# A change to a kernel

A Trainium2 kernel in raw Bass. Each change is traced through the code before it is run; then its result is given, and at the end why.

## The inputs

The reference program's inputs, by name, type and shape:

~~~text
x: float32 [4, 512, 512]
ctx_2048: float32 [4, 512, 512]
g_xattn: float32 [1]
g_ffn: float32 [1]
L0_ffn_gamma: float32 [512]
L0_ffn_beta: float32 [512]
L0_ffn_mu: float32 [512, 16, 128]
L0_ffn_scale: float32 [1]
L0_ffn_W1: float32 [16, 512, 128]
L0_ffn_b1: float32 [16, 128]
L0_ffn_W2: float32 [16, 128, 512]
L0_ffn_b2: float32 [16, 512]
~~~

## The kernel

This version passes the check below. Parts that the changes do not touch are left out, as marked.

~~~python
from contextlib import ExitStack
import concourse.bass as bass
from concourse import mybir
ALU = mybir.AluOpType
ACT = mybir.ActivationFunctionType
AX_X = mybir.AxisListType.X
F32 = mybir.dt.float32
F32R = mybir.dt.float32r
F16 = mybir.dt.float16
BF16 = mybir.dt.bfloat16
I32 = mybir.dt.int32
P = 128
# ... lines 13 to 15 left out
EXP_MASK = 0x7F800000
UNIT = 2.0 ** 13
LOGIT_ROOM = 60.0
def flamingo_block(nc, x, ctx_w, g_xattn, g_ffn, gamma, beta, mu, scale, w1, b1, w2, b2, out):
    B, N, D = x.shape
    _, E, S = mu.shape
    H = w1.shape[2]
    KD = D // P
    NT = N // P
    G = 4
    NG = E // G
    W = G * S
    assert S == P and H == P and N == 512 and D == 512 and W == 512 and NG == 4 and NT == 4 and KD == 4
    x_rows = x.rearrange("b n d -> (b n) d")
    ctx_rows = ctx_w.rearrange("b n d -> (b n) d")
# ... lines 31 to 35 left out
    with ExitStack() as es:
        def sb(name, shape, dt=F32):
            return es.enter_context(nc.sbuf_tensor(name, shape, dt))
        def sem(name):
            return es.enter_context(nc.semaphore(name))
        acc = [es.enter_context(nc.psum_tensor(f"acc{t}", [P, D], F32)) for t in range(NT)]
        ps_l = es.enter_context(nc.psum_tensor("ps_l", [P, N], F32))
        ps_zh = es.enter_context(nc.psum_tensor("ps_zh", [P, N], F32))
        ps_t = es.enter_context(nc.psum_tensor("ps_t", [P, N], F32))
        ps_y = es.enter_context(nc.psum_tensor("ps_y", [P, N], F32))
# ... lines 46 to 66 left out
        w1_max = sb("w1_max", [P, KD])
        w1_unit = sb("w1_unit", [P, 5])
# ... lines 69 to 71 left out
        work = sb("work", [P, 2, 2, D])
# ... lines 73 to 78 left out
        amax = sb("amax", [P, 2, 4])
        amax_all = sb("amax_all", [P, 2, 4])
        quant = sb("quant", [P, 2, 4])
# ... lines 82 to 95 left out
        def by_block(ap):
            return ap.rearrange("p (k c) -> p k c", c=P)
        with nc.sbuf_tensor("prod", [P, 2, D], F32) as prod:
            pass
        massT_hi = sb("massT_hi", [E, N], F32R)
        massT_lo = sb("massT_lo", [E, N], F32R)
        b2_raw, diag, ones = prod[0:E, 0, :], by_block(eT[:, 0, :]), hn[:, 0, :]
        with nc.sbuf_tensor("mu_raw", [P, KD, E * S], F32) as mu_raw, nc.sbuf_tensor("w1_raw", [P, KD, E * H], F32) as w1_raw:
# ... lines 104 to 108 left out
        eT_hi = sb("eT_hi", [P, G, N], F32R)
        eT_lo = sb("eT_lo", [P, G, N], F32R)
        h_hi = sb("h_hi", [P, G, H], F32R)
        h_lo = sb("h_lo", [P, G, H], F32R)
        z_hi = sb("z_hi", [P, N], F32R)
        z_lo = sb("z_lo", [P, N], F32R)
        last = sb("last", [P, NT, D])
        x1_dram = nc.dram_tensor("x1_dram", [B * N, D], F32, kind="Internal").ap()
        consts_in, b2_in, b1_in = sem("consts_in"), sem("b2_in"), sem("b1_in")
        mu_in = [sem(f"mu_in{i}") for i in range(KD)]
        w1_in = [sem(f"w1_in{i}") for i in range(KD)]
        w2_in = sem("w2_in")
        x_in = [sem(f"x_in{t}") for t in range(NT)]
        ctx_in = [sem(f"ctx_in{i}") for i in range(2)]
        x1_stored = [sem(f"x1_stored{t}") for t in range(NT)]
        last_in = [sem(f"last_in{t}") for t in range(NT)]
        out_written = [sem(f"out_written{t}") for t in range(NT)]
        pool_const, ones_done = sem("pool_const"), sem("ones_done")
        tanh_done, dve_small, dve_w1 = sem("tanh_done"), sem("dve_small"), sem("dve_w1")
        mu_squared, mu_summed, mu_clamped, mu_rooted = sem("mu_squared"), sem("mu_summed"), sem("mu_clamped"), sem("mu_rooted")
        mu_added = sem("mu_added")
        mu_diag, mu_spread, mu_scaled, mu_hi_done, mu_lo_done = sem("mu_diag"), sem("mu_spread"), sem("mu_scaled"), sem("mu_hi_done"), sem("mu_lo_done")
        w1_all_max, w1_hi_done, w1_lo_done = sem("w1_all_max"), sem("w1_hi_done"), sem("w1_lo_done")
        w_amax_done, w_amax_all = sem("w_amax_done"), sem("w_amax_all")
        x_var_done, x_rstd_done = sem("x_var_done"), sem("x_rstd_done")
        q_scale_done, q_scaled, q_step_done = sem("q_scale_done"), sem("q_scaled"), sem("q_step_done")
        q_done, q_turned, q_copied = sem("q_done"), sem("q_turned"), sem("q_copied")
        prod_done, prod_scaled, prod_added = sem("prod_done"), sem("prod_scaled"), sem("prod_added")
        var1_done, rstd1_done, var2_done, rstd2_done = sem("var1_done"), sem("rstd1_done"), sem("var2_done"), sem("rstd2_done")
        ln_done, affine_done, squares_done, l2_done = sem("ln_done"), sem("affine_done"), sem("squares_done"), sem("l2_done")
        rl2_done, unit_done, unit_turned, uT_hi_done, uT_lo_done = (sem("rl2_done"), sem("unit_done"), sem("unit_turned"),
                                                                    sem("uT_hi_done"), sem("uT_lo_done"))
        dve_early, dve_link, pool_early, pool_link = sem("dve_early"), sem("dve_link"), sem("pool_early"), sem("pool_link")
        w2_half, w2_split, held = sem("w2_half"), sem("w2_split"), sem("held")
        l_done, y_done, h_done, z_done, t_done, f_done = (sem("l_done"), sem("y_done"), sem("h_done"), sem("z_done"),
                                                          sem("t_done"), sem("f_done"))
        exp_done, gelu_done, y_hi_done, z_hi_done, e_hi_done = (sem("exp_done"), sem("gelu_done"), sem("y_hi_done"),
                                                                sem("z_hi_done"), sem("e_hi_done"))
        rden_done, hn_done, hb_done, h_hi_done, h_lo_done = (sem("rden_done"), sem("hn_done"), sem("hb_done"),
                                                             sem("h_hi_done"), sem("h_lo_done"))
        y_lo_done, z_lo_done, eT_hi_done, eT_lo_done = sem("y_lo_done"), sem("z_lo_done"), sem("eT_hi_done"), sem("eT_lo_done")
        e_lo_done, e_sum_done = sem("e_lo_done"), sem("e_sum_done")
        mass_sum_done, mass_turned, mass_split, zr_done = (sem("mass_sum_done"), sem("mass_turned"), sem("mass_split"),
                                                            sem("zr_done"))
        sums_done, out_ready = sem("sums_done"), sem("out_ready")
        W1_LINKS, DVE_LINKS, POOL_LINKS = KD + 5, 72, 12
        EARLY_BANKS = (ps_y, ps_l, ps_zh, ps_t)
        FIRST_Q = 3 * NT
        class Chain:
            def __init__(self, engine, semaphore, start=0):
                self.engine, self.semaphore, self.start, self.count = engine, semaphore, start, 0
            def then(self, instruction):
                self.count += 1
                instruction.then_inc(self.semaphore, 1)
                self.engine.wait_ge(self.semaphore, self.start + self.count)
# ... lines 164 to 171 left out
        def nth_product(b, t, kb):
            return b * (NT * KD) + ((t // 2) * 2 * KD + 2 * kb + t % 2)
        def banks16(bank):
            return bank[:, 0:D // 2].bitcast(BF16)
        def u_view(u, par, t):
            return u[:, :].rearrange("p (a k n) -> p a k n", a=2, k=KD)[:, bass.ds(par, 1), :, t * P:(t + 1) * P].rearrange(
                "p a k n -> p (a k) n")
        mu_squares = [flat(eT[:, :, :])] + [flat(half_of[:, k:k + 2, :]).bitcast(F32) for half_of, k in ((mu_hi, 0), (mu_hi, 2), (mu_lo, 0))]
        def z_place(j, final):
# ... lines 181 to 186 stand in the diff
        @block.sync
        def _(sp):
# ... lines 189 to 195 stand in the diff
                sp.wait_ge(prod_added, nth_product(b, t, KD - 1) + 1)
                sp.dma_start(x1_dram[bass.ds(b * N + t * P, P), :], x1[:, t, :]).then_inc(x1_stored[t], 16)
            def load_b1(n, g):
                if n is not None:
                    sp.wait_ge(hb_done, n)
                sp.dma_start(b1_bc[:, :], b1_flat[bass.ds(g * W, W)].partition_broadcast(P)).then_inc(b1_in, 16)
            def load_w2(b, *experts):
                for e in experts:
                    sp.wait_ge(w2_split, b * E + e)
                    sp.dma_start(w2_raw[:, :], w2_dram[:, e % E, :]).then_inc(w2_in, 16)
            def outputs(b):
                for t in range(NT):
                    sp.wait_ge(out_written[t], (b + 1) * 16)
                    hold(sp)
                    sp.wait_ge(x1_stored[t], b * 16 + 16)
                    sp.dma_start(last[:, t, :], x1_dram[bass.ds(b * N + t * P, P), :]).then_inc(last_in[t], 16)
                for t in range(NT):
                    sp.wait_ge(out_ready, nth(b, t) + 1)
# ... lines 214 to 232 stand in the diff
            for t in range(NT):
                store_x1(0, t)
            sp.wait_ge(unit_turned, NT)
            for t in range(NT):
                load_ctx(1, t, 2 * NT + t, True)
                sp.wait_ge(x1_stored[t], 16)
                load_x(1, t)
            with sp.Fori(0, B - 1) as b:
# ... lines 241 to 252 left out
                sp.wait_ge(unit_turned, nth(b + 1, NT - 1) + 1)
# ... lines 254 to 257 left out
                for t in range(NT):
                    sp.wait_ge(x1_stored[t], b * 16 + 32)
# ... lines 260 to 271 left out
            for t in range(NT):
                sp.wait_ge(out_written[t], 16 * B + 16)
        @block.gpsimd
        def _(pool):
            def reduce_weights(b, t):
# ... lines 277 to 279 left out
                nc.gpsimd.partition_all_reduce(amax_all[:, w, :], amax[:, w, :], P, bass.bass_isa.ReduceOp.max).then_inc(w_amax_all, 1)
# ... lines 281 to 291 left out
            def l2(b, t):
                root(b, t, 3, squares_done, 4, half[:, :], l2_done)
            def round_(n, w, link, first=False):
# ... lines 295 to 299 left out
                nc.gpsimd.tensor_tensor(q16[:, w, :], a, m, ALU.subtract).then_inc(q_done, 1)
            def add(b, t, kb):
                pool.wait_ge(prod_scaled, nth_product(b, t, kb) + 1)
                nc.gpsimd.tensor_tensor(x1[:, t, :], x1[:, t, :], prod[:, t % 2, :], ALU.add).then_inc(prod_added, 1)
            def affine(b, t, link):
                y = y_of(b, t)
                pool.wait_ge(ln_done, nth(b, t) + 1)
                link.then(nc.gpsimd.tensor_tensor(y, y, gam[:, :], ALU.mult))
                nc.gpsimd.tensor_tensor(y, y, bet[:, :], ALU.add).then_inc(affine_done, 1)
            def split_w2(b, e):
                i, s = b * E + e, e % 2
                pool.wait_ge(w2_in, i * 16 + 16)
                pool.wait_ge(f_done, i + 1)
                hold(pool)
                nc.gpsimd.tensor_scalar(w2_hi[:, s, :], w2_raw[:, :], 1.0, 1.0, ALU.mult, ALU.mult).then_inc(w2_half, 1)
                pool.wait_ge(w2_half, i + 1)
                nc.gpsimd.tensor_tensor(w2_lo[:, s, :], w2_raw[:, :], w2_hi[:, s, :].bitcast(F32), ALU.subtract).then_inc(w2_split, 1)
# ... lines 317 to 325 left out
            def add_squares(k):
                pool.wait_ge(mu_squared, k + 1)
                total.then(nc.gpsimd.tensor_tensor(mu_squares[0], mu_squares[0], mu_squares[k], ALU.add))
# ... lines 329 to 337 left out
            for kb in (0, 1):
                for i in (0, 1):
                    add(0, i, kb)
            pool.wait_ge(mu_clamped, 1)
            nc.gpsimd.tensor_tensor(mu_norm[:, 1, :], mu_norm[:, 0, :], mhalf[:, :], ALU.pow).then_inc(mu_rooted, 1)
# ... lines 343 to 350 stand in the diff
            def low_mu(k):
                pool.wait_ge(mu_hi_done, k + 1)
                nc.gpsimd.tensor_tensor(mu_lo[:, k, :], mu_raw[:, k, :], mu_hi[:, k, :], ALU.subtract).then_inc(mu_lo_done, 1)
            both(rstd1, 0)
            both(lambda b, i: add(b, i, 0), 2)
            both(lambda b, i: add(b, i, 1), 2)
            both(rstd2, 0)
# ... lines 358 to 363 stand in the diff
            both(rstd2, 2)
            low_mu(1)
            both(lambda b, i: affine(b, i, link), 2)
            low_mu(2)
            both(l2, 2)
# ... lines 369 to 371 left out
            def batch(b, aside):
                link = Chain(pool, pool_link, b * POOL_LINKS)
                n_x, n_w = b * (2 * NT) + FIRST_Q, b * (2 * NT) + (FIRST_Q + NT)
                if not aside:
                    for e in range(E):
                        split_w2(b, e)
                    return
                x_rstd(b + 1, 0)
                split_w2(b, 0)
                x_rstd(b + 1, 1)
                split_w2(b, 1)
# ... lines 383 to 398 left out
                split_w2(b, 6)
# ... lines 400 to 404 left out
                split_w2(b, 7)
# ... lines 406 to 411 left out
                split_w2(b, 8)
                affine(b + 1, 0, link)
                add(b + 1, 3, 2)
                add(b + 1, 2, 3)
# ... lines 416 to 428 stand in the diff
                split_w2(b, 10)
                split_w2(b, 11)
                reduce_weights(b + 2, 0)
                reduce_weights(b + 2, 1)
                split_w2(b, 12)
                round_(n_w, 0, link)
                round_(n_w + 1, 1, link)
                split_w2(b, 13)
                reduce_weights(b + 2, 2)
                reduce_weights(b + 2, 3)
                split_w2(b, 14)
                round_(n_w + 2, 0, link)
                round_(n_w + 3, 1, link)
                split_w2(b, 15)
                assert link.count == POOL_LINKS, link.count
            with pool.Fori(0, B - 1) as b:
                batch(b, True)
            batch(B - 1, False)
        @block.scalar
# ... lines 448 to 457 stand in the diff
                nc.scalar.activation(wT[:, :, t * P:(t + 1) * P], by_block(banks16(bank)), ACT.Copy).then_inc(q_copied, 1)
            def keep_x(n, t, bank):
                act.wait_ge(q_turned, n + 1)
                nc.scalar.activation(qT[:, t, :, :], by_block(banks16(bank)), ACT.Copy).then_inc(q_copied, 1)
            def squares(b, t):
                act.wait_ge(affine_done, nth(b, t) + 1)
                w = t % 2
                scratch = eT[:, t, :] if isinstance(b, int) else work[:, w, 1, :]
                nc.scalar.activation(scratch, y_of(b, t), ACT.Square, accum_out=norm[:, w, 3:4]).then_inc(squares_done, 1)
            def unit(b, t):
                act.wait_ge(rl2_done, nth(b, t) + 1)
                nc.scalar.activation(y_of(b, t), y_of(b, t), ACT.Copy, scale=norm[:, t % 2, 5:6]).then_inc(unit_done, 1)
            def keep_u(b, t, par, bank):
                act.wait_ge(unit_turned, nth(b, t) + 1)
                hold(act)
                nc.scalar.activation(u_view(uT_hi, par, t), by_block(bank[:, :]), ACT.Copy).then_inc(uT_hi_done, 1)
# ... lines 474 to 480 left out
            def split_y(i, j, par):
                act.wait_ge(y_done, i + j + 1)
                hold(act)
                nc.scalar.activation(y_hi[:, j, :], ps_y[:, :], ACT.Copy, scale=y_scale[:, bass.ds(par * NT + j, 1)]).then_inc(y_hi_done, 1)
            def split_e(i, j):
                act.wait_ge(t_done, i + j + 1)
                nc.scalar.activation(e_hi[:, j, :, :], ps_t[:, :].rearrange("p (t s) -> p t s", s=S), ACT.Copy).then_inc(e_hi_done, 1)
            def split_z(i, j, final):
                bank, hi, _ = z_place(j, final)
                act.wait_ge(z_done, i + j + 1)
                nc.scalar.activation(hi, bank[:, :], ACT.Copy).then_inc(z_hi_done, 1)
# ... lines 492 to 512 left out
            def batch(b, follows):
                n_x, n_w = b * (2 * NT) + FIRST_Q, b * (2 * NT) + (FIRST_Q + NT)
                this, after = b % 2, (b + 1) % 2
                def aside(g, at):
# ... lines 517 to 539 left out
                    elif at == (2, "y0"):
                        unit(b + 1, 1)
                    elif at == (2, "e0"):
                        keep_u(b + 1, 0, after, ps_y)
                    elif at == (2, "z1"):
                        keep_u(b + 1, 1, after, ps_t)
                    elif at == (2, "e1"):
                        squares(b + 1, 2)
                    elif at == (2, "x2"):
                        squares(b + 1, 3)
                    elif at == (2, "z2"):
                        unit(b + 1, 2)
# ... lines 552 to 559 stand in the diff
                    elif at == (3, "y1"):
                        keep_w(n_w, 0, ps_l)
                    elif at == (3, "e1"):
                        scale_blocks(n_w + 2, 0)
                        scale_blocks(n_w + 3, 1)
                        keep_w(n_w + 1, 1, ps_y)
                    elif at == (3, "e2"):
                        keep_w(n_w + 2, 2, ps_y)
                    elif at == (3, "e3"):
                        keep_w(n_w + 3, 3, ps_l)
                for g in range(NG):
                    group(b, g, follows or g < NG - 1, after if g == NG - 1 else this, aside)
# ... lines 572 to 574 left out
            for k in range(KD):
# ... lines 576 to 580 left out
                keep(n + 1, n % NT + 1, ps_y)
# ... lines 582 to 584 left out
            def high_w1(k):
                act.wait_ge(w1_in[k], 16)
                if k == 0:
                    act.wait_ge(dve_w1, W1_LINKS)
                nc.scalar.activation(w1_hi[:, k, :], w1_raw[:, k, :], ACT.Copy, scale=w1_unit[:, 3:4]).then_inc(w1_hi_done, 1)
            def high_mu(k):
                act.wait_ge(mu_scaled, k + 1)
                nc.scalar.activation(mu_hi[:, k, :], mu_raw[:, k, :], ACT.Copy).then_inc(mu_hi_done, 1)
# ... lines 593 to 623 stand in the diff
                batch(b, True)
            batch(B - 1, False)
        @block.vector
        def _(dve):
            def statistics(src, w, link, done):
                link.then(nc.vector.bn_stats(stat[:, w, 0:6], src))
                hold(dve)
                link.then(nc.vector.bn_aggr(stat[:, w, 6:8], stat[:, w, 0:6]))
                nc.vector.tensor_scalar(stat[:, w, 7:8], stat[:, w, 7:8], LN_EPS, None, ALU.add).then_inc(done, 1)
            def standardise(dst, src, w, col, waits, n):
                dve.wait_ge(waits, n + 1)
# ... lines 635 to 641 stand in the diff
                dve.wait_ge(w_amax_all, nth(b, t) + 1)
                link.then(nc.vector.tensor_scalar(w_dequant[:, :, t], amax_all[:, w, :], W_EPS, 1.0 / FP8_MAX, ALU.max, ALU.mult))
                nc.vector.reciprocal(quant[:, w, :], w_dequant[:, :, t]).then_inc(q_scale_done, 1)
            def x_stats(b, t, link):
                dve.wait_ge(x_in[t], b * 16 + 16)
                statistics(x1[:, t, :], t % 2, link, x_var_done)
            def x_scale(b, t, n, link, first=False):
                w = t % 2
                a = work[:, w, 0, :]
                dve.wait_ge(q_done, n - 1)
                link.then(standardise(a, x1[:, t, :], w, 0, x_rstd_done, nth(b, t)))
                link.then(nc.vector.tensor_reduce(amax[:, w, :], by_block(a), AX_X, ALU.max, apply_absolute_value=True))
                link.then(nc.vector.tensor_scalar(x_dequant[:, t, :], amax[:, w, :], ACT_EPS, 1.0 / FP8_MAX, ALU.max, ALU.mult))
                link.then(nc.vector.reciprocal(quant[:, w, :], x_dequant[:, t, :]))
                nc.vector.tensor_scalar(x_dequant[:, t, :], x_dequant[:, t, :], tgx[:, :], None, ALU.mult).then_inc(q_scale_done, 1)
            def step(n, w, link):
                a, m = work[:, w, 0, :], work[:, w, 1, :]
                dve.wait_ge(q_scaled, n + 1)
                link.then(nc.vector.tensor_scalar(m.bitcast(I32), a.bitcast(I32), EXP_MASK, None, ALU.bitwise_and))
                nc.vector.tensor_scalar(m, m, 2.0 ** -6, 1.5 * 2.0 ** 20, ALU.max, ALU.mult).then_inc(q_step_done, 1)
            def early_round(n, w, link):
# ... lines 663 to 667 left out
                nc.vector.tensor_tensor(q16[:, w, :], a, m, ALU.subtract).then_inc(q_done, 1)
            def dequants(t, link):
                link.then(nc.vector.tensor_tensor(dequant[:, t % 2, :, :], spread(x_dequant[:, t, :], NT), w_dequant[:, :, :], ALU.mult))
            def scale_product(b, t, kb, bank, first=False):
# ... lines 672 to 675 left out
                nc.vector.tensor_tensor(by_block(prod[:, w, :]), by_block(bank[:, :]), spread(dequant[:, w, kb, :]), ALU.mult).then_inc(prod_scaled, 1)
            def stats1(b, t, link):
                dve.wait_ge(prod_added, nth_product(b, t, KD - 1) + 1)
                statistics(x1[:, t, :], t % 2, link, var1_done)
            def stats2(b, t, link):
                y = y_of(b, t)
                if t >= 2 and not isinstance(b, int):
                    dve.wait_ge(unit_turned, nth(b, t) - 1)
                link.then(standardise(y, x1[:, t, :], t % 2, 1, rstd1_done, nth(b, t)))
                statistics(y, t % 2, link, var2_done)
# ... lines 686 to 688 left out
            def rl2(b, t, par, link):
                w = t % 2
                dve.wait_ge(l2_done, nth(b, t) + 1)
                link.then(nc.vector.tensor_scalar(norm[:, w, 4:5], norm[:, w, 4:5], L2_EPS, None, ALU.max))
                link.then(nc.vector.tensor_scalar(y_scale[:, bass.ds(par * NT + t, 1)], norm[:, w, 4:5], w1_unit[:, 4:5], None, ALU.mult))
                link.then(nc.vector.reciprocal(norm[:, w, 5:6], norm[:, w, 4:5]))
                nc.vector.tensor_scalar(norm[:, w, 5:6], norm[:, w, 5:6], UNIT, None, ALU.mult).then_inc(rl2_done, 1)
            def split_u(b, t, par, bank):
                dve.wait_ge(uT_hi_done, nth(b, t) + 1)
                nc.vector.tensor_tensor(u_view(uT_lo, par, t), by_block(bank[:, :]), u_view(uT_hi, par, t), ALU.subtract).then_inc(uT_lo_done, 1)
            def split_y(i, j, par):
                dve.wait_ge(y_hi_done, i + j + 1)
                nc.vector.scalar_tensor_tensor(y_lo[:, j, :], ps_y[:, :], y_scale[:, bass.ds(par * NT + j, 1)], y_hi[:, j, :].bitcast(F32),
                                               ALU.mult, ALU.subtract).then_inc(y_lo_done, 1)
# ... lines 703 to 719 left out
            def group(b, g, follows, par, aside):
# ... lines 721 to 723 left out
                nc.vector.reciprocal(rden[:, :], den[:, :]).then_inc(rden_done, 1)
                dve.wait_ge(rden_done, n)
                dve.wait_ge(h_done, n)
                nc.vector.tensor_tensor(hn[:, :, :], by_block(ps_y[:, :]), spread(rden[:, :]), ALU.mult).then_inc(hn_done, 1)
                dve.wait_ge(hn_done, n)
                dve.wait_ge(b1_in, n * 16)
                nc.vector.tensor_tensor(hn[:, :, :], hn[:, :, :], by_block(b1_bc[:, :]), ALU.add).then_inc(hb_done, 1)
# ... lines 731 to 751 left out
            def batch(b, follows):
                n_x, n_w = b * (2 * NT) + FIRST_Q, b * (2 * NT) + (FIRST_Q + NT)
                this, after = b % 2, (b + 1) % 2
                link = Chain(dve, dve_link, b * DVE_LINKS)
                def aside(g, at):
# ... lines 757 to 804 left out
                    elif at == (1, "y1"):
                        scale_product(b + 1, 2, 0, ps_l)
                    elif at == (1, "e1"):
                        stats1(b + 1, 1, link)
                        scale_product(b + 1, 3, 0, ps_y)
                    elif at == (1, "z2"):
                        scale_product(b + 1, 2, 1, ps_t)
                        stats2(b + 1, 0, link)
                    elif at == (1, "y2"):
                        scale_product(b + 1, 3, 1, ps_l)
                    elif at == (1, "e2"):
                        scale_product(b + 1, 2, 2, ps_y)
                    elif at == (1, "e3"):
                        scale_product(b + 1, 3, 2, ps_l)
                        stats2(b + 1, 1, link)
                        layernorm(b + 1, 0)
                    elif at == (2, "n"):
                        scale_product(b + 1, 2, 3, ps_zh)
                    elif at == (2, "h"):
                        scale_product(b + 1, 3, 3, ps_t)
# ... lines 825 to 850 stand in the diff
                    elif at == (3, "n"):
                        w_scale(b + 2, 0, n_w, link)
                        w_scale(b + 2, 1, n_w + 1, link)
                    elif at == (3, "z0"):
                        step(n_w, 0, link)
                        step(n_w + 1, 1, link)
                    elif at == (3, "z1"):
                        w_amax(b + 2, 2)
                        w_amax(b + 2, 3)
                    elif at == (3, "y1"):
                        w_scale(b + 2, 2, n_w + 2, link)
                        w_scale(b + 2, 3, n_w + 3, link)
                    elif at == (3, "e1"):
                        step(n_w + 2, 0, link)
                        step(n_w + 3, 1, link)
                for g in range(NG):
                    if g == NG - 1:
                        dve.wait_ge(e_sum_done, b * E + E)
                        nc.vector.tensor_copy(mass_sum[:, :, :], mass[:, bass.ds(this * NT, NT), :]).then_inc(mass_sum_done, 1)
                        nc.vector.tensor_reduce(z_row[:, :], mass[:, bass.ds(this * NT, NT), :], AX_X, ALU.add).then_inc(zr_done, 1)
                        dve.wait_ge(zr_done, b * 3 + 1)
                        nc.vector.reciprocal(z_inv[:, :], z_row[:, :]).then_inc(zr_done, 1)
                        dve.wait_ge(zr_done, b * 3 + 2)
                        nc.vector.tensor_scalar(z_inv[:, :], z_inv[:, :], tgf[:, :], None, ALU.mult).then_inc(zr_done, 1)
# ... lines 875 to 878 left out
                else:
                    dve.wait_ge(f_done, B * E + 2)
# ... lines 881 to 885 left out
            def w1_largest(k):
                dve.wait_ge(w1_in[k], 16)
                w.then(nc.vector.tensor_reduce(w1_max[:, k:k + 1], w1_raw[:, k, :], AX_X, ALU.max, apply_absolute_value=True))
# ... lines 889 to 894 left out
            def scale_mu(k):
                for i in range(NT):
                    cols = slice(i * W, (i + 1) * W)
                    ins = nc.vector.tensor_tensor(mu_raw[:, k, cols], mu_raw[:, k, cols], acc[i][:, :], ALU.mult)
                ins.then_inc(mu_scaled, 1)
# ... lines 900 to 903 left out
            def step_and_round(n):
                for i in (n, n + 1):
                    step(i, i % 2, link)
                for i in (n, n + 1):
                    early_round(i, i % 2, link)
# ... lines 909 to 915 left out
            for t in range(0, NT, 2):
# ... lines 917 to 920 left out
                step_and_round(NT + t)
            s = Chain(dve, dve_small)
            s.then(nc.vector.tensor_scalar(logit_scale[:, :], sc_in[:, :], 1.0 / (UNIT * UNIT), None, ALU.mult))
            s.then(nc.vector.tensor_reduce(shift[:, :], sc_in[:, :], AX_X, ALU.max, apply_absolute_value=True))
            s.then(nc.vector.tensor_scalar(shift[:, :], shift[:, :], LOGIT_ROOM, None, ALU.subtract))
            s.then(nc.vector.tensor_scalar(shift[:, :], shift[:, :], 0.0, -1.0, ALU.max, ALU.mult))
            dve.wait_ge(b2_in, 16)
            s.then(nc.vector.tensor_copy(b2_hi[:, :], b2_raw))
            s.then(nc.vector.tensor_tensor(b2_lo[:, :], b2_raw, b2_hi[:, :].bitcast(F32), ALU.subtract))
            dequants(0, link)
            dequants(1, link)
            products(0, 0)
            products(0, 1)
# ... lines 934 to 939 stand in the diff
                    dve.wait_ge(mu_spread, e - 3)
# ... lines 941 to 955 stand in the diff
            products(2, 0)
            both(lambda b, i: stats2(b, i, link), 0)
            products(2, 1)
            dve.wait_ge(mu_spread, E)
            scale_mu(0)
            both(layernorm, 0)
# ... lines 962 to 967 stand in the diff
            both(lambda b, i: rl2(b, i, 0, link), 0)
            both(lambda b, i: stats2(b, i, link), 2)
            low_w1(0)
            both(layernorm, 2)
            split_u(0, 0, 0, ps_t)
            split_u(0, 1, 0, ps_y)
            low_w1(1)
            low_w1(2)
            both(lambda b, i: rl2(b, i, 0, link), 2)
# ... lines 977 to 994 stand in the diff
        @block.tensor
        def _(pe):
            def three(out, terms, start=True, stop=True, check=True):
                todo = []
                for a_hi, a_lo, b_hi, b_lo in terms:
                    todo += [(a_hi, b_hi), (a_hi, b_lo), (a_lo, b_hi)]
                for n, (a, c) in enumerate(todo):
                    ins = nc.tensor.matmul(out, a, c, start=start and n == 0, stop=stop and n == len(todo) - 1,
                                           skip_group_check=not check)
                return ins
            def turn_q(n, w, bank):
                pe.wait_ge(q_done, n + 1)
                for kb in range(KD):
                    ins = nc.tensor.transpose(banks16(bank)[:, kb * P:(kb + 1) * P], q16[:, w, kb * P:(kb + 1) * P], ident16[:, :])
                ins.then_inc(q_turned, 1)
            def product(b, t, kb, bank, n_q):
                pe.wait_ge(q_copied, n_q)
                nc.tensor.matmul(bank[:, :], qT[:, t, kb, :], wT[:, kb, :], start=True, stop=True).then_inc(prod_done, 1)
            def turn_u(b, t, bank):
                pe.wait_ge(unit_done, nth(b, t) + 1)
                for kb in range(KD):
                    ins = nc.tensor.transpose(bank[:, kb * P:(kb + 1) * P], y_of(b, t)[:, kb * P:(kb + 1) * P], ident[:, :])
                ins.then_inc(unit_turned, 1)
# ... lines 1018 to 1021 left out
            def logits(i, j, g, par):
                cols = bass.ds(g * W + j * S, S)
                base = u_base(par)
                three(ps_l[:, :], [(mu_hi[:, k, cols], mu_lo[:, k, cols], uT_hi[:, bass.ds(base + k * N, N)],
                                    uT_lo[:, bass.ds(base + k * N, N)]) for k in range(KD)]).then_inc(l_done, 1)
            def project(i, j, g, par):
                cols = bass.ds(g * W, W)
                base = u_base(par)
                three(ps_y[:, :], [(uT_hi[:, bass.ds(base + (k * N + j * P), P)], uT_lo[:, bass.ds(base + (k * N + j * P), P)],
                                    w1_hi[:, k, cols], w1_lo[:, k, cols]) for k in range(KD)]).then_inc(y_done, 1)
            def turn(i, j):
                pe.wait_ge(exp_done, i + j + 1)
                for t in range(NT):
                    ins = nc.tensor.transpose(ps_t[:, t * P:(t + 1) * P], eT[:, j, t * P:(t + 1) * P], ident[:, :])
                ins.then_inc(t_done, 1)
# ... lines 1037 to 1039 left out
            def slot_pass(i, j, t, n):
                cols = slice(j * H, (j + 1) * H)
                return one(n, ps_y[:, cols], e_hi[:, j, t, :], e_lo[:, j, t, :], y_hi[:, t, cols], y_lo[:, t, cols], t == 0, t == NT - 1)
            def slots(i, j):
                pe.wait_ge(e_lo_done, i + j + 1)
                for t in range(NT):
                    for n in range(3):
                        ins = slot_pass(i, j, t, n)
                if j == G - 1:
                    ins.then_inc(h_done, 1)
# ... lines 1050 to 1058 left out
            def expand(i, j, first=False, final=False):
                pe.wait_ge(z_lo_done, i + j + 1)
                pe.wait_ge(w2_split, i + j + 1)
                for t in range(NT):
                    for n in range(3):
                        ins = expand_pass(j, t, n, first, final)
                ins.then_inc(f_done, 1)
            def expand_pass(j, t, n, first, final):
                _, hi, lo = z_place(j, final)
                rows = slice(t * P, (t + 1) * P)
                return one(n, acc[t][:, :], hi[:, rows], lo[:, rows], w2_hi[:, j % 2, :], w2_lo[:, j % 2, :], first, False, check=False)
            def batch(b, follows):
                n_x, n_w = b * (2 * NT) + FIRST_Q, b * (2 * NT) + (FIRST_Q + NT)
                this, after = b % 2, (b + 1) % 2
                plan = {
                    (0, "c1"): ("x", 0), (0, "b1"): ("x", 1), (0, "a2"): ("p", 0, 0), (0, "c2"): ("p", 1, 0), (0, "b2"): ("p", 0, 1),
                    (0, "c3"): ("p", 1, 1),
                    (1, "bs"): ("x", 2), (1, "as"): ("p", 0, 2), (1, "a0"): ("x", 3), (1, "c0"): ("p", 1, 2), (1, "b0"): ("p", 0, 3),
# ... lines 1077 to 1083 stand in the diff
                    plan[(3, "a1")] = ("m",)
                bank_of = {"a": ps_t, "b": ps_y, "c": ps_l}
                def read(g, place):
                    what = plan.get((g % NG, place))
                    if what is None:
# ... lines 1089 to 1126 left out
                def turn_masses():
                    pe.wait_ge(mass_sum_done, b + 1)
                    for t in range(NT):
                        ins = nc.tensor.transpose(ps_t[0:E, t * P:(t + 1) * P], mass_sum[:, t, :], ident[:, :])
                    ins.then_inc(mass_turned, 1)
# ... lines 1132 to 1136 left out
                for g in range(NG):
# ... lines 1138 to 1196 left out
                    for t in range(NT):
                        for k in range(3):
                            ins = expand_pass(G - 1, t, k, False, False)
                            if t == NT - 1 and k == 2:
                                ins.then_inc(f_done, 1)
                            slot_pass(i + G, 1, t, k)
                    if g == NG - 1:
                        pe.wait_ge(mass_split, b * 2 + 2)
                        pe.wait_ge(e_lo_done, i + G + 3)
                        for t in range(NT):
                            for k in range(3):
                                ins = mass_pass(t, k)
                                if t == NT - 1 and k == 2:
                                    ins.then_inc(sums_done, 1)
# ... lines 1211 to 1235 left out
            pe.wait_ge(mu_added, KD - 1)
            for e in range(E):
                ins = nc.tensor.matmul(acc[0][:, e:e + 1], mu_squares[0][:, e * S:(e + 1) * S], ones[:, 0:1], start=True, stop=True)
            ins.then_inc(mu_summed, 1)
            for e in range(E):
                pe.wait_ge(mu_diag, e + 1)
                nc.tensor.matmul(acc[e // G][:, e % G * S:(e % G + 1) * S], ones, diag[:, e % 4, :], start=True, stop=True).then_inc(mu_spread, 1)
# ... lines 1243 to 1245 left out
            for kb in range(KD):
                early_product(2, kb)
                early_product(3, kb)
            pe.wait_ge(prod_scaled, NT * KD)
            for t, bank in enumerate((ps_t, ps_y, ps_l, ps_zh)):
# ... lines 1251 to 1253 left out
            pe.wait_ge(mu_lo_done, KD)
            for j in range(G):
# ... lines 1256 to 1258 left out
                if j == 0:
                    pe.wait_ge(w1_lo_done, KD)
                else:
                    pe.wait_ge(y_lo_done, j)
                project(0, j, 0, 0)
# ... lines 1264 to 1276 stand in the diff
_INS = ["x", "ctx_2048", "g_xattn", "g_ffn", "L0_ffn_gamma", "L0_ffn_beta", "L0_ffn_mu", "L0_ffn_scale",
        "L0_ffn_W1", "L0_ffn_b1", "L0_ffn_W2", "L0_ffn_b2"]
def kernel(**inputs):
    import numpy as _np
    import concourse.bacc as _bacc
# ... lines 1282 to 1293 left out
~~~

## The check

Each version is built for the chip and then run in the instruction-level simulator with its race detector on. The run must end, and the outputs must be finite and agree with the reference within bounds. A version can fail by a data race, a semaphore race, a deadlock, NaN or inf, wrong values, a read of memory that it has not written, or a refusal by the build. The simulator fills memory that was never written with NaN and refuses most reads of bytes that still belong to an earlier tile.

## Change 1, to the kernel above

~~~diff
--- before.py
+++ after.py
@@ -181,6 +181,8 @@
             if final:
                 return (ps_zh, ps_l, ps_y, ps_zh)[j], y_hi[:, j, :], y_lo[:, j, :]
             return ps_zh, z_hi[:, :], z_lo[:, :]
+        def ctx_place(b, t):
+            return prod[:, t % 2, :] if isinstance(b, int) and b == 0 and t >= 2 else work[:, t % 2, 0, :]
         def y_of(b, t):
             return work[:, t % 2, t // 2 if isinstance(b, int) else 0, :]
         block = es.enter_context(nc.Block())
@@ -189,7 +191,7 @@
             def load_ctx(b, t, n, later):
                 if later:
                     sp.wait_ge(q_done, n - 1)
-                sp.dma_start(work[:, t % 2, 0, :], ctx_rows[bass.ds((b % B) * N + t * P, P), :]).then_inc(ctx_in[t % 2], 16)
+                sp.dma_start(ctx_place(b, t), ctx_rows[bass.ds((b % B) * N + t * P, P), :]).then_inc(ctx_in[t % 2], 16)
             def load_x(b, t):
                 sp.dma_start(x1[:, t, :], x_rows[bass.ds((b % B) * N + t * P, P), :]).then_inc(x_in[t], 16)
             def store_x1(b, t):
@@ -214,19 +216,18 @@
                     sp.dma_start(out_rows[bass.ds(b * N + t * P, P), :], last[:, t, :]).then_inc(out_written[t], 16)
             for t in range(NT):
                 sp.sem_inc(out_written[t], 16)
-            for t in range(2):
+            for t in range(NT):
                 load_ctx(0, t, t, False)
             for dst, src in ((gx, g_xattn), (gf, g_ffn), (sc_in, scale), (gam, gamma), (bet, beta)):
                 sp.dma_start(dst[:, :], src.partition_broadcast(P)).then_inc(consts_in, 16)
             for t in range(NT):
                 load_x(0, t)
             sp.dma_start(mu_raw[:, 0, :], mu_dram[:, 0]).then_inc(mu_in[0], 16)
-            for t in range(2, NT):
-                load_ctx(0, t, t, True)
             for k in range(1, KD):
                 sp.dma_start(mu_raw[:, k, :], mu_dram[:, k]).then_inc(mu_in[k], 16)
             for k in range(KD):
                 sp.dma_start(w1_raw[:, k, :].rearrange("p (c h) -> p c h", h=H), w1_dram[:, k]).then_inc(w1_in[k], 16)
+            sp.wait_ge(q_scaled, NT)
             sp.dma_start(b2_raw, b2).then_inc(b2_in, 16)
             load_b1(None, 0)
             sp.dma_start(w2_raw[:, :], w2_dram[:, 0, :]).then_inc(w2_in, 16)
@@ -343,8 +344,6 @@
             for kb in (2, 3):
                 for i in (0, 1):
                     add(0, i, kb)
-            pool.wait_ge(dve_w1, KD + 1)
-            nc.gpsimd.partition_all_reduce(w1_unit[:, 1:2], w1_unit[:, 0:1], P, bass.bass_isa.ReduceOp.max).then_inc(w1_all_max, 1)
             def both(stage, t):
                 stage(0, t)
                 stage(0, t + 1)
@@ -358,6 +357,8 @@
             both(lambda b, i: add(b, i, 2), 2)
             both(lambda b, i: affine(b, i, link), 0)
             both(lambda b, i: add(b, i, 3), 2)
+            pool.wait_ge(dve_w1, KD + 1)
+            nc.gpsimd.partition_all_reduce(w1_unit[:, 1:2], w1_unit[:, 0:1], P, bass.bass_isa.ReduceOp.max).then_inc(w1_all_max, 1)
             both(rstd1, 2)
             both(l2, 0)
             low_mu(0)
@@ -416,13 +417,13 @@
                 affine(b + 1, 1, link)
                 add(b + 1, 3, 3)
                 l2(b + 1, 0)
+                l2(b + 1, 1)
                 rstd1(b + 1, 2)
-                l2(b + 1, 1)
+                split_w2(b, 9)
                 rstd1(b + 1, 3)
-                split_w2(b, 9)
                 rstd2(b + 1, 2)
+                affine(b + 1, 2, link)
                 rstd2(b + 1, 3)
-                affine(b + 1, 2, link)
                 affine(b + 1, 3, link)
                 l2(b + 1, 2)
                 l2(b + 1, 3)
@@ -448,10 +449,13 @@
         def _(act):
             def scale_blocks(n, w):
                 act.wait_ge(q_scale_done, n + 1)
-                a = work[:, w, 0, :]
+                a = source = work[:, w, 0, :]
+                if isinstance(n, int) and 2 <= n < NT:
+                    source = ctx_place(0, n)
+                    act.wait_ge(q_done, n - 1)
                 for kb in range(KD):
                     cols = slice(kb * P, (kb + 1) * P)
-                    ins = nc.scalar.activation(a[:, cols], a[:, cols], ACT.Copy, scale=quant[:, w, kb:kb + 1])
+                    ins = nc.scalar.activation(a[:, cols], source[:, cols], ACT.Copy, scale=quant[:, w, kb:kb + 1])
                 ins.then_inc(q_scaled, 1)
             def keep_w(n, t, bank):
                 act.wait_ge(q_turned, n + 1)
@@ -552,8 +556,8 @@
                     elif at == (2, "y2"):
                         keep_u(b + 1, 2, after, ps_l)
                         unit(b + 1, 3)
-                    elif at == (2, "e2"):
-                        keep_u(b + 1, 3, after, ps_y)
+                    elif at == (2, "e3"):
+                        keep_u(b + 1, 3, after, ps_l)
                     elif at == (3, "x0"):
                         scale_blocks(n_w, 0)
                         scale_blocks(n_w + 1, 1)
@@ -593,31 +597,32 @@
             def both(stage, t):
                 stage(0, t)
                 stage(0, t + 1)
-            high_w1(0)
-            high_w1(1)
             high_mu(0)
-            high_w1(2)
             high_mu(1)
             both(squares, 0)
+            high_w1(0)
             high_mu(2)
             both(unit, 0)
-            high_w1(3)
+            high_w1(1)
             keep_u(0, 0, 0, ps_t)
             keep_u(0, 1, 0, ps_y)
             high_mu(3)
+            high_w1(2)
+            high_w1(3)
             both(squares, 2)
             both(unit, 2)
             keep_u(0, 2, 0, ps_l)
             keep_u(0, 3, 0, ps_zh)
             for j in range(G):
                 exp(0, j, False)
-                n = 2 * NT + j // 2 * 2
                 split_y(0, j, 0)
+                n = 2 * NT + j
                 if j % 2 == 0:
                     scale_blocks(n, 0)
                     scale_blocks(n + 1, 1)
                 split_e(0, j)
-                if j % 2 == 1:
+                if j >= 2:
+                    n = 2 * NT + 2 * (j - 2)
                     keep_w(n, n % NT, acc[n % NT])
                     keep_w(n + 1, n % NT + 1, acc[n % NT + 1])
             with act.Fori(0, B - 1) as b:
@@ -635,7 +640,7 @@
                 return nc.vector.tensor_scalar(dst, src, stat[:, w, 6:7], norm[:, w, col:col + 1], ALU.subtract, ALU.mult)
             def w_amax(b, t):
                 dve.wait_ge(ctx_in[t % 2], b * 32 + (t // 2) * 16 + 16)
-                nc.vector.tensor_reduce(amax[:, t % 2, :], by_block(work[:, t % 2, 0, :]), AX_X, ALU.max,
+                nc.vector.tensor_reduce(amax[:, t % 2, :], by_block(ctx_place(b, t)), AX_X, ALU.max,
                                         apply_absolute_value=True).then_inc(w_amax_done, 1)
             def w_scale(b, t, n, link):
                 w = t % 2
@@ -825,26 +830,27 @@
                         layernorm(b + 1, 1)
                     elif at == (2, "z0"):
                         rl2(b + 1, 0, after, link)
+                        rl2(b + 1, 1, after, link)
+                    elif at == (2, "y0"):
                         stats1(b + 1, 2, link)
-                    elif at == (2, "y0"):
-                        rl2(b + 1, 1, after, link)
-                        stats1(b + 1, 3, link)
                     elif at == (2, "e0"):
                         split_u(b + 1, 0, after, ps_y)
+                        stats1(b + 1, 3, link)
                         stats2(b + 1, 2, link)
                     elif at == (2, "z1"):
                         split_u(b + 1, 1, after, ps_t)
-                        stats2(b + 1, 3, link)
                         layernorm(b + 1, 2)
                     elif at == (2, "y1"):
+                        stats2(b + 1, 3, link)
+                    elif at == (2, "e1"):
                         layernorm(b + 1, 3)
                     elif at == (2, "z2"):
                         rl2(b + 1, 2, after, link)
                     elif at == (2, "y2"):
                         rl2(b + 1, 3, after, link)
                         split_u(b + 1, 2, after, ps_l)
-                    elif at == (2, "e2"):
-                        split_u(b + 1, 3, after, ps_y)
+                    elif at == (2, "e3"):
+                        split_u(b + 1, 3, after, ps_l)
                     elif at == (3, "s"):
                         w_amax(b + 2, 0)
                         w_amax(b + 2, 1)
@@ -934,6 +940,7 @@
             w1_largest(0)
             dve.wait_ge(mu_summed, 1)
             nc.vector.tensor_scalar(mu_norm[:, 0, :], acc[0][:, 0:E], L2_EPS * L2_EPS, None, ALU.max).then_inc(mu_clamped, 1)
+            w1_largest(1)
             dve.wait_ge(mu_rooted, 1)
             for e in range(E):
                 if e >= 4:
@@ -941,15 +948,6 @@
                 nc.vector.tensor_scalar(diag[:, e % 4, :], ident[:, :], mu_norm[:, 1, e:e + 1], UNIT, ALU.mult, ALU.mult).then_inc(mu_diag, 1)
             products(0, 2)
             products(0, 3)
-            for k in range(1, KD):
-                w1_largest(k)
-            w.then(nc.vector.tensor_reduce(w1_unit[:, 0:1], w1_max[:, :], AX_X, ALU.max))
-            dve.wait_ge(w1_all_max, 1)
-            w.then(nc.vector.tensor_scalar(w1_unit[:, 2:3].bitcast(I32), w1_unit[:, 1:2].bitcast(I32), EXP_MASK, None, ALU.bitwise_and))
-            w.then(nc.vector.tensor_scalar(w1_unit[:, 2:3], w1_unit[:, 2:3], 2.0 ** -100, 2.0 ** -14, ALU.max, ALU.mult))
-            w.then(nc.vector.reciprocal(w1_unit[:, 3:4], w1_unit[:, 2:3]))
-            w.then(nc.vector.tensor_scalar(w1_unit[:, 4:5], w1_unit[:, 2:3], 1.0 / UNIT, None, ALU.mult))
-            assert w.count == W1_LINKS
             both(lambda b, i: stats1(b, i, link), 0)
             dequants(2, link)
             dequants(3, link)
@@ -962,6 +960,15 @@
             products(2, 2)
             scale_mu(1)
             products(2, 3)
+            w1_largest(2)
+            w1_largest(3)
+            w.then(nc.vector.tensor_reduce(w1_unit[:, 0:1], w1_max[:, :], AX_X, ALU.max))
+            dve.wait_ge(w1_all_max, 1)
+            w.then(nc.vector.tensor_scalar(w1_unit[:, 2:3].bitcast(I32), w1_unit[:, 1:2].bitcast(I32), EXP_MASK, None, ALU.bitwise_and))
+            w.then(nc.vector.tensor_scalar(w1_unit[:, 2:3], w1_unit[:, 2:3], 2.0 ** -100, 2.0 ** -14, ALU.max, ALU.mult))
+            w.then(nc.vector.reciprocal(w1_unit[:, 3:4], w1_unit[:, 2:3]))
+            w.then(nc.vector.tensor_scalar(w1_unit[:, 4:5], w1_unit[:, 2:3], 1.0 / UNIT, None, ALU.mult))
+            assert w.count == W1_LINKS
             scale_mu(2)
             both(lambda b, i: stats1(b, i, link), 2)
             scale_mu(3)
@@ -977,18 +984,23 @@
             low_w1(3)
             split_u(0, 2, 0, ps_l)
             split_u(0, 3, 0, ps_zh)
+            def amax_and_scale(t):
+                for i in (t, t + 1):
+                    w_amax(1, i)
+                for i in (t, t + 1):
+                    w_scale(1, i, 2 * NT + i, link)
             for j in range(G):
-                t, n = j // 2 * 2, 2 * NT + j // 2 * 2
-                if j % 2 == 0:
-                    for i in (t, t + 1):
-                        w_amax(1, i)
-                    for i in (t, t + 1):
-                        w_scale(1, i, 2 * NT + i, link)
+                if j == 0:
+                    amax_and_scale(0)
                 split_y(0, j, 0)
                 split_eT(0, j, False)
                 split_e(0, 0, j, 0)
-                if j % 2 == 0:
-                    step_and_round(n)
+                if j == 0:
+                    step_and_round(2 * NT)
+                elif j == 1:
+                    amax_and_scale(2)
+                elif j == 2:
+                    step_and_round(2 * NT + 2)
             with dve.Fori(0, B - 1) as b:
                 batch(b, True)
             batch(B - 1, False)
@@ -1077,7 +1089,7 @@
                     (1, "a1"): ("p", 1, 3), (1, "c1"): ("p", 2, 0), (1, "b1"): ("p", 3, 0), (1, "a2"): ("p", 2, 1), (1, "c2"): ("p", 3, 1),
                     (1, "b2"): ("p", 2, 2), (1, "c3"): ("p", 3, 2),
                     (2, "bs"): ("p", 2, 3), (2, "as"): ("p", 3, 3),
-                    (2, "b0"): ("u", 0), (2, "a1"): ("u", 1), (2, "c2"): ("u", 2), (2, "b2"): ("u", 3),
+                    (2, "b0"): ("u", 0), (2, "a1"): ("u", 1), (2, "c2"): ("u", 2), (2, "c3"): ("u", 3),
                     (3, "c1"): ("w", 0), (3, "b1"): ("w", 1), (3, "b2"): ("w", 2), (3, "c3"): ("w", 3),
                 } if follows else {}
                 if follows:
@@ -1264,13 +1276,15 @@
                 if j >= 1:
                     pe.wait_ge(e_sum_done, j)
                 turn(0, j)
-                if j % 2 == 1:
-                    for n in (j - 1, j):
+                if j == 2:
+                    for n in (0, 1):
                         turn_q(2 * NT + n, n % 2, acc[n])
             pe.wait_ge(exp_done, G)
             pe.wait_ge(y_lo_done, G)
             for j in range(G):
                 slots(0, j)
+            for n in (2, 3):
+                turn_q(2 * NT + n, n % 2, acc[n])
             with pe.Fori(0, B - 1) as b:
                 batch(b, True)
             batch(B - 1, False)
~~~

### Trace

1. Hunks in order.
 - `ctx_place(b, t)` is new: for literal `b == 0` and `t >= 2` it names `prod[:, t % 2, :]`, otherwise `work[:, t % 2, 0, :]`.
 - `load_ctx` writes through it, still incrementing `ctx_in[t % 2]`.
 - SP start: all four context loads go out with `later=False`, the later pair is removed, and `sp.wait_ge(q_scaled, NT)` now stands before the b2 load into `b2_raw`.
 - Pool prologue: the `w1_unit` all-reduce moves after the last adds.
 - Pool batch: `l2(1)`, `split_w2(b, 9)`, `rstd1(3)` and `affine(2)` are reordered.
 - ACT: `scale_blocks` gets a separate source and a `q_done` wait. `keep_u` 3 moves from (2,"e2") on `ps_y` to (2,"e3") on `ps_l`. `high_w1` moves later, and `keep_w` moves to j = 2, 3.
 - DVE: `w_amax` reads `ctx_place`, and `w1_largest` and its chain move. The batch slots for rl2, stats1, stats2, layernorm and split_u shift. `amax_and_scale` runs at j = 0, 1 and `step_and_round` at j = 0, 2.
 - PE: plan entry u 3 goes to "c3". `turn_q` runs at j = 2, and again after the slots.

2. Bytes of `prod`. It is `[P, 2, D]` F32, 4096 bytes per partition, whose scope ends at once. `massT_hi` and `massT_lo` (2048 bytes each, E partitions) may then lie on it. Those are mass data of a batch, written long after the first contexts are consumed. `b2_raw` is `prod[0:E, 0, :]`. Could the b2 load overwrite context tile 2? SP first waits `q_scaled >= 4`. ACT increments it in `scale_blocks(3)`, after `scale_blocks(2)` on the same in-order engine. DVE's `w_amax(0,2)` precedes `quant`, and with it `q_scale_done`. Both readers are finished, so this overlap is ordered.

3. Could the first `scale_product` write `prod` too early? Its PE input needs quantised and turned x tiles, n = 4 onward. They follow the weights' n = 0..3 on the q counters. DVE also waits `b2_in` and copies `b2_raw` before `products(0, 0)`. That order holds.

4. `scale_blocks(2, 0)` writes `work[:, 0, 0, :]` from `prod[:, 0, :]`. Tile 0's rounding reads `work[:, 0, 0, :]` until `q_done = 1`, and the new wait is `q_done >= n - 1 = 1`. For n = 3 it is 2. Both operands are F32 SBUF, legal for ACT. With n = 4 the condition is false and x uses `work` as before. With n = 8 and up the context is in `work`, which agrees with `ctx_place(1, t)`.

5. Semaphore of the four loads. SP now issues:
 - load 0: `work[:, 0, 0, :]`, `ctx_in[0]` +16;
 - load 1: `work[:, 1, 0, :]`, `ctx_in[1]` +16;
 - load 2: `prod[:, 0, :]`, `ctx_in[0]` +16;
 - load 3: `prod[:, 1, :]`, `ctx_in[1]` +16.

 With `later=False` no wait separates them. Before the change load 2 had `sp.wait_ge(q_done, 1)`, which implied that tile 0 had been loaded, reduced and rounded. Loads 0 and 2 were then never in flight together.

6. The waiter is `dve.wait_ge(ctx_in[t % 2], b * 32 + (t // 2) * 16 + 16)`. For (0,0) the value is 16; for (0,2) it is 32. Can increments of load 2 help to meet 16? The Trainium skill's DMA page says that a DMA's up-to-16 engines finish independently, each with its own +1. It says that completion is not FIFO per issuing engine, and that two DMAs in flight on one semaphore let the wait pass early. With twelve +1 from load 0 and four from load 2 the count is 16 while parts of tile 0 are missing. `w_amax(0, 0)` would then reduce unwritten bytes of `work`. Same queue order does not help, since the engines finish independently.

7. Does another line close it? The wait for 32 is a total and is sound. The wait for 16 has no companion in `w_amax`. `q_scaled` on SP comes after all four loads. Some early DVE lines (909 to 915) are left out, so a preceding wait there is not visible. A wait on `q_done` before tile 0 is read could not exist, since tile 0 comes first. The other multi-load streams have one semaphore per item (`mu_in[k]`, `w1_in[k]`, `x_in[t]`). `consts_in` takes five increments, and its waits are not printed. The same fault holds for `ctx_in[1]` with loads 1 and 3.

8. Batch 1 contexts: `load_ctx(1, t, 8 + t, True)` waits `q_done >= 7 + t`. For t = 2 that is 9, so tile (1,0) has been rounded. `w_amax(1,0)` waits for 48, with 32 already final. No mixing there.

9. Moved w1 chain. The Pool all-reduce waits `dve_w1 >= 5`. DVE reaches the fifth link after `products(2, 3)`, whose scaled products feed the Pool adds in front of the all-reduce. Pool's `affine` 0 and 1 need `layernorm` 0 and 1, earlier on DVE. DVE then waits `w1_all_max`, with stats1(2) behind it, and Pool's `rstd1(2)` comes after the all-reduce. No cycle. The links still total 4 + 1 + 4 = 9 = `W1_LINKS`. ACT's `high_w1(0)` follows squares 0 and 1, which need only the affines.

10. Prologue quantisation of batch 1. DVE `amax_and_scale(2)` at j = 1 needs the loads at `q_done` 9 and 10, met by rounds 8 and 9 at j = 0. ACT `scale_blocks(10)` at j = 2 follows it. PE turns 8 and 9 at j = 2, after `turn(0, 2)`, which waits only for exp and sums. ACT keeps n = 8, 9 at j = 2 and 10, 11 at j = 3, using `acc[0..3]`. PE's late `turn_q(10)` and `turn_q(11)` come after the slots, whose `e_lo_done` comes from DVE's `split_e`, which follows ACT's `split_e(0, 3)`, issued before those keeps. No cycle.

11. Batch body. stats2(3) waits `unit_turned` at two tiles; u 1 is read at "a1", with its ACT and DVE use at z1, ahead of y1. `split_w2(b, 9)` waits `f_done >= b * E + 10`; the final wait `B * E + 2` shows two extra increments, so this is expert 7 of group 1, finished before group 2's middle. The pairing "c3" with "e3" and `ps_l` matches groups 1 and 3. `rl2(1)` at z0 needs squares of tile 1, whose ACT slot is left out. The `DVE_LINKS` calls are only reordered, so their count is unchanged.

12. Weighing. The aliasing of `prod` is ordered, and the reorderings show no cycle. The standing fault is the removed `q_done` wait: `ctx_in[0]` and `ctx_in[1]` each carry two DMAs in flight while a wait for 16 is outstanding. It is met at DVE's first context reads, ahead of everything else changed. The forecast is a semaphore race. A data race on `work` is its other face, and a pass remains possible only if the detector treats one queue's completions as ordered.

Verdict before the run: it fails with a semaphore race (chance of passing: 17 in 100).

### Result

The version failed with a semaphore race.

~~~text
SemaphoreRace: DVE (I-1845) waits for semaphore $116 ctx_in0 >= 16, which can be met by SP (I-56) (incremented it to 16) and also by SP (I-58) (incremented it to 32): on hardware the wait may pass after either.
~~~

## Trying a fix

Steps 5 and 6 found it: DVE's I-1845 is the wait of `w_amax(0, 0)` on `ctx_in0`, and SP's I-56 and I-58 are context loads 0 and 2. Each of the four loads needs its own semaphore; this cures `ctx_in[1]` too and keeps the early loads.

~~~diff
--- before.py
+++ after.py
@@ -120,5 +120,5 @@
         w2_in = sem("w2_in")
         x_in = [sem(f"x_in{t}") for t in range(NT)]
-        ctx_in = [sem(f"ctx_in{i}") for i in range(2)]
+        ctx_in = [sem(f"ctx_in{t}") for t in range(NT)]
         x1_stored = [sem(f"x1_stored{t}") for t in range(NT)]
         last_in = [sem(f"last_in{t}") for t in range(NT)]
@@ -192,5 +192,5 @@
                 if later:
                     sp.wait_ge(q_done, n - 1)
-                sp.dma_start(ctx_place(b, t), ctx_rows[bass.ds((b % B) * N + t * P, P), :]).then_inc(ctx_in[t % 2], 16)
+                sp.dma_start(ctx_place(b, t), ctx_rows[bass.ds((b % B) * N + t * P, P), :]).then_inc(ctx_in[t], 16)
             def load_x(b, t):
                 sp.dma_start(x1[:, t, :], x_rows[bass.ds((b % B) * N + t * P, P), :]).then_inc(x_in[t], 16)
@@ -640,5 +640,5 @@
                 return nc.vector.tensor_scalar(dst, src, stat[:, w, 6:7], norm[:, w, col:col + 1], ALU.subtract, ALU.mult)
             def w_amax(b, t):
-                dve.wait_ge(ctx_in[t % 2], b * 32 + (t // 2) * 16 + 16)
+                dve.wait_ge(ctx_in[t], b * 16 + 16)
                 nc.vector.tensor_reduce(amax[:, t % 2, :], by_block(ctx_place(b, t)), AX_X, ALU.max,
                                         apply_absolute_value=True).then_inc(w_amax_done, 1)
~~~

Each semaphore now gets one load per batch, so batch b's wait is for `b * 16 + 16`. The next load of the same t is issued only after a `q_done` wait that follows the earlier read, so no two are in flight together. Two more semaphores are needed. The risks are a left-out line that uses `ctx_in` with the old counts, and a fault in the moved slots that this race hid. A pass is more likely than not. Chance of passing: 77 in 100.

The patched version passed the check.

The run confirms that one semaphore per context tile removes the race, for `ctx_in[1]` as well. The patched version was not run on a chip. The patch cures the fault: it adds no wait and keeps the four early loads and the moved slots, at the price of two more semaphores. The forecast's pacing of later loads, and that no other line uses `ctx_in`, rested partly on left-out lines. No hunk was tested alone.

## Why change 1 failed

The deciding rule is in the Trainium skill's DMA page: a DMA's engines finish independently, so two DMAs in flight on one semaphore can fill the count of the first before its data has landed. Before the change, `sp.wait_ge(q_done, n - 1)` held the third load back until tile 0 had been rounded, and the fourth until tile 1 had. A chip could be harmed too: `w_amax` may reduce a tile only partly landed. That is not run.

The trace in hindsight. The verdict was right, and for the true cause: steps 5 and 6 decided it.

Step 7 is false in "The other multi-load streams have one semaphore per item": `b1_in` and `w2_in` each serve many loads on one semaphore, paced by `hb_done` and `w2_split`. The finding does not rest on it.

Step 7 also left open a possible wait in the unprinted DVE lines; the message settles that none protects the wait. Step 11's `rl2(1)` and the place of `split_w2(b, 9)` rested on left-out lines. The pass of the patched version settles for the checker, taken together, the aliasing of `prod` and the reorderings in steps 2 to 4 and 8 to 11, not for a chip.

To carry over. When a wait that paced DMA issue is removed, list the DMAs that can now be in flight on each semaphore. If a wait counts the increments of one of them while another on the same semaphore may be in flight and is left out of the total, the wait does not prove that the first has landed. A wait for the sum of all of them is sound. So is a wait whose uncounted increments are ordered after it, or after the increments that it counts.
